# A change to a kernel

A Trainium2 kernel in raw Bass. Each change is traced through the code before it is run; then its result is given, and at the end why.

## The inputs

The reference program's inputs, by name, type and shape:

~~~text
x: float32 [32, 256, 256]
ctx_1024: float32 [32, 77, 256]
L0_xattn_Wk: float32 [256, 256]
L0_xattn_Wv: float32 [256, 256]
L0_xattn_bv: float32 [256]
L0_xattn_Wq: float32 [256, 256]
L0_xattn_bq: float32 [256]
L0_xattn_Wo: float32 [256, 256]
L0_xattn_bo: float32 [256]
L0_ffn_norm_w: float32 [256]
L0_ffn_Wg: float32 [8, 256]
L0_ffn_Wq: float32 [256, 256]
L0_ffn_Wk: float32 [8, 256, 256]
L0_ffn_Wv: float32 [8, 256, 256]
L0_ffn_Wf: float32 [8, 256, 256]
L0_ffn_gnorm_w: float32 [256]
L0_ffn_Wo: float32 [256, 256]
~~~

## The kernel

This version passes the check below. Parts that the changes do not touch are left out, as marked.

~~~python
from contextlib import ExitStack
import concourse.bass as bass
from concourse import mybir
ALU = mybir.AluOpType
ACT = mybir.ActivationFunctionType
F32 = mybir.dt.float32
I32 = mybir.dt.int32
AX = mybir.AxisListType.X
P = 128
B, T, D = 32, 256, 256
K = 77
E, HEADS, HD = 8, 4, 64
TPB = T // P
KT = D // P
NT = B * T // P
EPS = 1e-5
ISQ = D ** -0.5
GN = 1.0 / 8.0
REG = B * T + P
NCH = 2 * B * T // P + E - 1
EVEN = NCH - NCH % 2
PADROW = E * REG
NG = B // 2
TG = 2 * TPB
WPC = KT * E * 3 * D // NG
RW = 2 * D + 4
CB_, CN_, CE_, CU_ = 2 * D, 2 * D + 1, 2 * D + 2, 2 * D + 3
NOUT = B * T + P
def wait(eng, sem, count):
    if isinstance(count, int) and count <= 0:
        return
    eng.wait_ge(sem, count)
def turns(eng, first, lo, hi, last, body, per=2):
    for b in range(first, lo):
        body(b, b % per)
    with eng.Fori(lo // per, hi // per) as i:
        for u in range(per):
            body(i * per + u, u)
    for b in range(hi, last):
        body(b, b % per)
def hold(eng, sem):
    eng.sem_inc(sem, 1)
def within(b, lo, hi):
    return not isinstance(b, int) or lo <= b < hi
def upto(count):
    return min(count, NCH) if isinstance(count, int) else count
def ahead(count):
    return min(count, 2 * NG) if isinstance(count, int) else count
def xattn_gsa_moe(nc, x, ctxT, wk, wq, wv, woT, bqc, bvc, bo, nwc, wqgT, wfkvT, gwc, fwoT, out):
    with ExitStack() as ctx:
        def sb(name, shape, dt=F32):
            return ctx.enter_context(nc.sbuf_tensor(name, shape, dt))
        S = {}
        def sem(*names):
            for n in names:
                S[n] = ctx.enter_context(nc.semaphore(n))
        rows_d = nc.dram_tensor("rows_d", [PADROW + P, RW], F32).ap()
        exp_d = nc.dram_tensor("exp_d", [NOUT, D], F32).ap()
        ps = ctx.enter_context(nc.psum_tensor("ps", [P, 8, 512], F32))
        X1 = sb("X1", [P, NT, D])
        W = sb("W", [P, KT, E * 3 * D])
        GW = sb("GW", [P, KT, D])
        ident = sb("ident", [P, P])
        triM = sb("triM", [P, P])
        triS = sb("triS", [P, P])
        cumT = sb("cumT", [P, P])
        halves = sb("halves", [P, 2])
        ones = sb("ones", [P, P])
        minus = sb("minus", [P, 1])
        mhalf = sb("mhalf", [P, TPB])
        epsc = sb("epsc", [P, 2])
        BNT = sb("BNT", [P, NT, 2])
        D21 = sb("D21", [P, NT])
        vtmp = sb("vtmp", [P, 3, KT])
        gcol = sb("gcol", [P, KT])
        PADR = sb("PADR", [P, RW])
        MACC = sb("MACC", [P, 2, 2, E])
        eoff = sb("eoff", [P, E])
        cio = sb("cio", [P, NCH])
        CNTI = sb("CNTI", [P, E], I32)
        NCI = sb("NCI", [P, E], I32)
        NCF = sb("NCF", [P, E])
        CEND = sb("CEND", [P, E])
        COEF = sb("COEF", [P, E])
        GE = sb("GE", [P, E, NCH])
        ECOL = sb("ECOL", [P, NCH])
        ECOLB = sb("ECOLB", [P, NCH])
        RTAB = sb("RTAB", [P, NCH])
        ETI = sb("ETI", [P, NCH], I32)
        RTI = sb("RTI", [P, NCH], I32)
        PDF = sb("PDF", [P, E])
        PDI = sb("PDI", [P, E], I32)
# ... lines 93 to 100 left out
        WQG = sb("WQG", [P, KT, D + E])
        MS1 = sb("MS1", [P, KT])
        MSN = sb("MSN", [P, KT])
        wrev = sb("wrev", [P, TG, E])
        CTX = sb("CTX", [P, 3, KT, 2, K])
        KQ = sb("KQ", [P, 2, 3, 2, K])
        VO = sb("VO", [P, 2, 2, D])
# ... lines 108 to 111 left out
        XNT = sb("XNT", [P, 2, TPB, KT, P])
        SS = sb("SS", [P, TG, K])
        MX = sb("MX", [P, TG])
        SM = sb("SM", [P, TG, K])
        PR = sb("PR", [P, TG, K + 1])
        RI = sb("RI", [P, TG])
        PT = sb("PT", [K + 1, TG, P])
# ... lines 119 to 123 left out
        ROW = sb("ROW", [P, 3, TG, RW])
        YT = sb("YT", [P, 2, TPB, KT, P])
        AQ = sb("AQ", [P, 2, TPB, D])
        EQ = sb("EQ", [P, 2, TPB, D])
        LQ = sb("LQ", [P, 2, TPB, D])
# ... lines 129 to 131 left out
        KEY = sb("KEY", [P, 2, TG])
        SEL = sb("SEL", [P, 2, TG, E])
        L2 = sb("L2", [P, TG, E])
        LG = sb("LG", [P, TG, E])
        MASK = sb("MASK", [P, 2, 3, E])
        POSK = sb("POSK", [P, 2, TG, E])
        IDF = sb("IDF", [P, 2, TG])
        IDX = sb("IDX", [P, 2, 2 * TG], I32)
        phase.close()
        ctx = keep
        X = sb("X", [P, 2, RW])
        META = sb("META", [P, 2, 6])
        IDO = sb("IDO", [P, 2, 1], I32)
        XT = sb("XT", [P, 2, 4, P])
        AB = sb("AB", [P, 2 * D])
        LN_ = sb("LN_", [P, 2 * D])
        LS = sb("LS", [P, 2, 2 * D])
        SG = sb("SG", [P, D])
        EG = sb("EG", [P, D])
        KV = sb("KV", [P, 2, 2, HEADS, HD])
        DEC = sb("DEC", [P, 2, D])
        EN = sb("EN", [P, D])
        EF = sb("EF", [P, 2, 2, 2])
        SIN = sb("SIN", [P, 2, D])
        SLA = sb("SLA", [P, 2, D])
        KST = sb("KST", [P, 2, 4, P])
        MSK = sb("MSK", [P, 2, P])
        RM = sb("RM", [P, 2, P])
        SEGL = sb("SEGL", [P, 2, 1])
        CONT = sb("CONT", [P, 2, 1])
        FAC = sb("FAC", [P, 2, 2])
        AM = sb("AM", [P, 2, HEADS, P])
        QTM = sb("QTM", [P, 2, 2, P])
        SP_ = sb("SP_", [P, 2, 2, 2, 2, HD])
        ST = sb("ST", [P, 2, 2, 2, HD])
        HK = sb("HK", [P, 2, 2, P])
        OKD = sb("OKD", [P, D])
        MXO = sb("MXO", [P, HEADS])
        SBO = sb("SBO", [P, D])
        EO = sb("EO", [P, D])
        SMO = sb("SMO", [P, HEADS])
        RIN = sb("RIN", [P, 2, HEADS])
        QVG = sb("QVG", [P, D])
        QVGT = sb("QVGT", [P, 2, 2, P])
        QVM = sb("QVM", [P, 2, 2, P])
        TM = sb("TM", [P, 2, HEADS, P])
        OV = sb("OV", [P, 2, D])
        WGT = sb("WGT", [P, 2, 1])
        DEN = sb("DEN", [P, 1])
        OC = W[:, 0, 0:8 * D].rearrange("p (u t d) -> p u t d", u=4, t=TPB)
        SQS = W[:, 0, 18 * D:20 * D].rearrange("p (t d) -> p t d", t=TPB)
        OT = W[:, 1, 4 * D:8 * D].rearrange("p (u t k n) -> p u t k n", u=2, t=TPB, k=KT)
        FO = W[:, 1, 8 * D:16 * D].rearrange("p (u t d) -> p u t d", u=4, t=TPB)
        SQ = sb("SQ", [P, 2, TPB])
        VE3 = sb("VE3", [P, 2, TPB])
        RS3 = sb("RS3", [P, 2, TPB])
        sem("d_w0", "d_w1", "d_w2", "d_W0", "d_W1", "d_x0", "d_x1", "d_x2", "d_c0", "d_c1", "d_c2", "d_pad",
            "d_scat0", "d_scat1", "d_scat2", "d_padw",
            "d_row0", "d_row1", "d_o0", "d_o1", "d_oc0", "d_oc1", "d_oc2", "d_oc3",
            "d_out0", "d_out1", "d_out2", "d_out3")
        sem("iota", "cmem", "csel", "halves", "foldq", "foldw", "foldg", "m_ps", "m1", "m2")
        sem("m1c", "vo_cb", "attn_ps", "bn1", "bn2", "cbcn", "ce", "comb", "d21", "kq", "kq_ps", "lg", "lsq", "macc",
            "mb2", "p", "pT", "pT_ps", "qg_ps", "rank_ps", "ri", "route", "routex", "rowq", "rstd1", "rstd1x", "s_ps",
            "sig2a", "sig2b", "siga", "sigb", "slot", "soft", "stat1", "stat2", "sump", "vo", "vo_ps", "wt", "x1",
            "xnT", "xnT_ps", "xnTx", "y", "yT", "yT_ps", "base", "turn")
        sem("tab", "tables", "zero", "states0", "d_zero", "den", "wgt")
        sem("xT_ps", "xT", "fk_ps", "seg_ps", "v_ps", "ab", "ex", "ln", "ls", "sg", "eg", "kk", "vv", "g_ps",
            "dec", "en", "ef", "sin", "seg", "last", "sla", "kT_ps", "kT", "msk", "rm", "segl",
            "cont", "fac", "a_ps", "am", "qtm", "h_ps", "sp", "st", "hk_ps", "hk", "ok_ps", "okd", "mxo", "sbo",
            "eo", "smo", "rin", "qvg", "qvgT_ps", "qvgT", "qvm", "t_ps", "tm", "ov_ps", "ov", "ido")
        sem("seg2", "seg3", "sq", "ve3", "rs3", "osT_ps", "osT", "fo_ps", "fo")
        block = ctx.enter_context(nc.Block())
        def phase_a_over(eng):
            eng.wait_ge(S["base"], 1)
            for u in range(3):
                eng.wait_ge(S[f"d_scat{u}"], 128 * len(range(u, NG, 3)))
        @block.sync
        def _(sp):
# ... lines 210 to 216 left out
            def load(m):
# ... lines 218 to 226 left out
                if m % 2:
                    e = m // 2
                    wait(sp, S["foldw"], 2 * e - 2)
                    sp.dma_start(W[:, :, e * WPC:(e + 1) * WPC], wfkvT[:, :, e * WPC:(e + 1) * WPC])\
                        .then_inc(S[f"d_W{e % 2}"], 16)
# ... lines 232 to 268 left out
            def batch(b, u):
                if isinstance(b, int):
                    nu = 2 * b - 6
                else:
                    sp.reg_add(used, b, -3)
                    sp.reg_mul(added, used, 2)
                    nu = added
                wait(sp, S["sq"], nu)
                sp.dma_start(OC[:, u], exp_d[bass.ds(b * T, T), :].rearrange("(p t) d -> p t d", t=TPB))\
                    .then_inc(S[f"d_oc{u}"], 16)
            turns(sp, 0, 4, B, B, batch, 4)
        @block.gpsimd
        def _(g):
            i_ = lambda t, pat, base, cm: nc.gpsimd.iota(t, pat, base=base, channel_multiplier=cm,
                                                         allow_small_or_imprecise_dtypes=True).then_inc(S["iota"], 1)
            g.memset(ident[:, :], 0.0).then_inc(S["cmem"], 1)
            g.memset(triM[:, :], 1.0).then_inc(S["cmem"], 1)
            g.memset(triS[:, :], 1.0).then_inc(S["cmem"], 1)
            g.memset(cumT[:, :], GN).then_inc(S["cmem"], 1)
            g.memset(ones[:, :], 1.0).then_inc(S["cmem"], 1)
            g.memset(mhalf[:, :], -0.5).then_inc(S["cmem"], 1)
            g.memset(minus[:, :], -1.0).then_inc(S["cmem"], 1)
            g.memset(epsc[:, 0:1], EPS).then_inc(S["cmem"], 1)
            g.memset(epsc[:, 1:2], EPS * EPS).then_inc(S["cmem"], 1)
            g.wait_ge(S["cmem"], 9)
            sel = lambda t, op, cm, st, fill: g.affine_select(
                out=t, in_=t, compare_op=op, fill=fill, base=0, pattern=[[st, P]], channel_multiplier=cm)\
                .then_inc(S["csel"], 1)
            sel(ident[:, :], ALU.not_equal, 1, -1, 1.0)
            i_(wrev[:, :, :], [[0, TG], [-1, E]], E, 0)
# ... lines 299 to 309 left out
            i_(PADR[:, CN_:CN_ + 1], [[0, 1]], B * T, 1)
            g.wait_ge(S["iota"], 7)
            g.wait_ge(S["zero"], 2)
            g.memset(PADR[:, CU_:CU_ + 1], 0.0).then_inc(S["zero"], 1)
            g.wait_ge(S["m_ps"], 1)
            g.memset(wtmp[:, :, :, :], 0.0).then_inc(S["zero"], 1)
            def pair(i):
                m, on = i - 2, 2 <= i < NG + 2
                if on:
                    wait(g, S[f"d_W{m // 2 % 2}"], 16 * (m // 4 + 1))
                    wp = W[:, m % 2, (m // 2) * WPC:(m // 2 + 1) * WPC]
                    g.tensor_tensor(wp, wp, vtmp[:, 2, m % 2:m % 2 + 1].broadcast_to([P, WPC]), ALU.mult)\
                        .then_inc(S["foldw"], 1)
                m, on = i - 3, 3 <= i < NG + 3
                if on:
# ... lines 325 to 365 left out
            def chunk(c, u):
                def at(k):
                    return c - k, (u + k) % 2, within(c, k, NCH + k)
# ... lines 369 to 375 left out
                        .then_inc(S["seg"], 1)
                m, w, on = at(3)
                if on:
                    wait(g, S["qvgT"], m + 1)
                    wait(g, S["ov_ps"], m - 1)
                    g.tensor_tensor(QVM[:, w], QVGT[:, w],
                                    RM[:, w].unsqueeze(1).broadcast_to([P, 2, P]), ALU.mult).then_inc(S["qvm"], 1)
                m, w, on = at(1)
                if on:
                    wait(g, S["ef"], m + 2)
                    wait(g, S["sp"], m - 1)
                    g.tensor_tensor(FAC[:, w, :], EF[:, 1 - w, :, 1], EF[:, w, :, 0], ALU.mult).then_inc(S["fac"], 1)
                    wait(g, S["sin"], m + 1)
                    wait(g, S["last"], m + 1)
                    wait(g, S["h_ps"], m - 1)
                    hold(g, S["turn"])
                    g.tensor_scalar(SLA[:, w], SIN[:, w], META[:, w, 3:4], 1.0, ALU.mult, ALU.mult)\
                        .then_inc(S["sla"], 1)
                    wait(g, S["ido"], m - 1)
                    hold(g, S["turn"])
                    g.tensor_tensor(META[:, w, 1:2], ECOL[:, bass.ds(m, 1)], X[:, w, CE_:CE_ + 1], ALU.subtract)\
                        .then_inc(S["seg2"], 1)
                    wait(g, S["seg2"], m + 1)
                    hold(g, S["turn"])
                    wait(g, S["wgt"], m - 1)
                    hold(g, S["turn"])
                    g.tensor_scalar(META[:, w, 4:5], META[:, w, 1:2], 0.0, X[:, w, CU_:CU_ + 1], ALU.is_equal, ALU.max)\
                        .then_inc(S["seg3"], 1)
# ... lines 404 to 407 left out
                if on:
# ... lines 409 to 412 left out
                    g.indirect_dma_start(exp_d, bass.IndirectOffsetOnAxis(ap=IDO[:, w, :], axis=0),
                                         OV[:, w, :], None, compute_op=ALU.add).then_inc(S[f"d_o{w}"], 16)
                m, w, on = at(0)
                if on:
# ... lines 417 to 445 left out
            g.wait_ge(S["segl"], 1)
            g.wait_ge(S["ef"], 1)
            g.wait_ge(S["states0"], 3)
            turns(g, 0, 6, EVEN, NCH + 3, chunk)
            def final(b, u):
                w = u % 2
                wait(g, S["fo"], 2 * b - 2)
                wait(g, S["sq"], 2 * b + 2)
                hold(g, S["turn"])
                g.tensor_scalar(VE3[:, w], SQ[:, w], 1.0 / D, EPS, ALU.mult, ALU.add).then_inc(S["ve3"], 1)
                wait(g, S["ve3"], b + 1)
                g.tensor_tensor(RS3[:, w, :], VE3[:, w], mhalf[:, 0:TPB], ALU.pow).then_inc(S["rs3"], 1)
            turns(g, 0, 4, B, B, final, 4)
        @block.tensor
        def _(pe):
            mm = nc.tensor.matmul
            tr = lambda o, i, n=P: nc.tensor.transpose(o, i, ident[0:n, 0:n])
            pe.wait_ge(S["d_w0"], 16 * 7)
            pe.wait_ge(S["csel"], 1)
            for i, (l, r) in enumerate(((0, 1), (2, 3))):
                for cb in range(KT):
# ... lines 467 to 473 left out
            for eb in range(KT):
                last = mm(ps[:, 3, 0:D], vtmp[:, 1, eb:eb + 1].broadcast_to([P, P]), wtmp[:, 3, eb, :],
                          start=(eb == 0), stop=(eb == KT - 1))
            last.then_inc(S["m_ps"], 1)
            pe.wait_ge(S["m1"], 3)
            pe.wait_ge(S["m2"], 2)
            def pair(i):
                m, on = i - 3, 3 <= i < NG + 3
# ... lines 482 to 544 left out
                if on:
# ... lines 546 to 549 left out
                    last.then_inc(S["yT_ps"], 1)
                    wait(pe, S["foldq"], 2)
                    wait(pe, S["yT"], 2 * m + 1)
                    for t in range(TPB):
# ... lines 554 to 567 left out
                if on:
                    wait(pe, S["foldq"], 2)
                    wait(pe, S["yT"], 2 * m + 2)
                    wait(pe, S["rowq"], 2 * m)
# ... lines 572 to 584 left out
                if on:
# ... lines 586 to 589 left out
                    for xb in range(KT):
                        for cb in range(KT):
                            mm(ps[:, 7, 2 * xb * K:2 * (xb + 1) * K], M1[:, cb, xb * P:(xb + 1) * P], cx[:, cb, :],
                               start=(cb == 0), stop=(cb == KT - 1))
                    for cb in range(KT):
                        last = mm(ps[:, 7, 4 * K:6 * K], wb[:, cb:cb + 1].broadcast_to([P, P]), cx[:, cb, :],
                                  start=(cb == 0), stop=(cb == KT - 1))
                    last.then_inc(S["kq_ps"], 1)
            for i in range(NG + 5):
                pair(i)
            pe.wait_ge(S["macc"], 2 * NG)
            pe.wait_ge(S["slot"], 3 * NG)
            mm(ps[:, 3, 0:E], ones[:, :], MACC[:, 0, 0, :], start=True, stop=True).then_inc(S["base"], 1)
            pe.wait_ge(S["tables"], 2)
            pe.wait_ge(S["csel"], 4)
            pe.wait_ge(S["foldw"], NG)
            pe.wait_ge(S["states0"], 3)
            pe.wait_ge(S["halves"], 5)
            nexte = [pe.alloc_register("next0"), pe.alloc_register("next1")]
            def expert(m, w):
                pe.reg_mov(nexte[w], pe.value_load(ETI[0:1, bass.ds(m, 1)], min_val=0, max_val=E - 1))
            def expert_of(w):
                return pe.snap(nexte[w], min_val=0, max_val=E - 1)
            def chunk(c, u):
                def at(k):
                    return c - k, (u + k) % 2, within(c, k, NCH + k)
                m, w, on = at(1)
                if on:
                    wait(pe, S["okd"], m)
                    wait(pe, S["kk"], m + 1)
                    wait(pe, S["sin"], m + 1)
                    for pr in range(2):
                        tr(ps[:, 1, 256 + pr * P:256 + (pr + 1) * P], SIN[:, w, pr * P:(pr + 1) * P])
                    for pr in range(2):
                        last = tr(ps[:, 1, pr * P:(pr + 1) * P], KV[:, w, 0, 2 * pr:2 * pr + 2, :])
                    last.then_inc(S["kT_ps"], 1)
                m, w, on = at(2)
                if on:
                    wait(pe, S["dec"], upto(m + 2))
                    wait(pe, S["qvg"], m + 1)
                    for pr in range(2):
                        last = tr(ps[:, 0, pr * P:(pr + 1) * P], QVG[:, pr * P:(pr + 1) * P])
                    last.then_inc(S["qvgT_ps"], 1)
                m, w, on = at(1)
                if on:
                    wait(pe, S["vv"], m + 1)
                    wait(pe, S["sp"], m + 1)
                    for pr in range(2):
# ... lines 638 to 640 left out
                if on:
                    wait(pe, S["rm"], m)
                    wait(pe, S["msk"], m)
                    wait(pe, S["seg"], m + 1)
                    tr(ps[:, 3, 0:P], META[:, w, 0:1].broadcast_to([P, P])).then_inc(S["seg_ps"], 1)
                m, w, on = at(1)
                if on:
# ... lines 648 to 672 left out
                if on:
                    wait(pe, S["hk"], m)
                    e = expert_of(w)
                    for k in range(KT):
                        last = mm(ps[:, 7, 0:D], XT[:, w, k, :],
                                  W[:, k, bass.ds(e * (3 * D) + 2 * D, D)], start=(k == 0), stop=(k == KT - 1))
                    last.then_inc(S["v_ps"], 1)
                m, w, on = at(-1)
                if on:
                    wait(pe, S["st"], 2 * m - 2)
                    wait(pe, S[f"d_row{w}"], 8 * (m - w) + 16)
                    for k in range(4):
                        last = tr(ps[:, 2, k * P:(k + 1) * P], X[:, w, k * P:(k + 1) * P])
                    last.then_inc(S["xT_ps"], 1)
                m, w, on = at(1)
                if on:
                    wait(pe, S["qtm"], m + 1)
                    wait(pe, S["hk"], m + 1)
                    wait(pe, S["am"], m + 1)
                    for pr in range(2):
                        mm(ps[:, 1, pr * P:(pr + 1) * P], QTM[:, w, pr, :], HK[:, w, pr, :],
                           start=True, stop=True)
                        for h in (2 * pr, 2 * pr + 1):
                            last = mm(ps[:, 1, h * HD:(h + 1) * HD], AM[:, w, h, :],
                                      SIN[:, w, h * HD:(h + 1) * HD], start=False, stop=True,
                                      skip_group_check=True)
                    last.then_inc(S["ok_ps"], 1)
                m, w, on = at(0)
                if on:
                    wait(pe, S["ls"], m + 1)
                    mm(ps[:, 0, 0:D], cumT[:, :], LS[:, w, 0:D], start=True, stop=True)
                    for pr in range(2):
                        last = mm(ps[:, 0, D + 2 * pr:D + 2 * pr + 2], LS[:, w, pr * P:(pr + 1) * P], halves[:, :],
                                  start=True, stop=True)
                    last.then_inc(S["g_ps"], 1)
                m, w, on = at(2)
                if on:
                    wait(pe, S["qvm"], m + 1)
                    wait(pe, S["tm"], m + 1)
                    wait(pe, S["xT"], upto(m + 4))
                    for pr in range(2):
                        mm(ps[:, 2, pr * P:(pr + 1) * P], QVM[:, w, pr, :], SP_[:, w, pr, 1, :, :],
                           start=True, stop=True)
                        for h in (2 * pr, 2 * pr + 1):
                            last = mm(ps[:, 2, h * HD:(h + 1) * HD], TM[:, w, h, :], KV[:, w, 1, h, :],
                                      start=False, stop=True, skip_group_check=True)
                    last.then_inc(S["ov_ps"], 1)
                m, w, on = at(-1)
                if on:
                    wait(pe, S["kk"], m)
                    wait(pe, S["xT"], m + 1)
                    e = expert_of(w)
                    for k in range(KT):
                        last = mm(ps[:, 6, :], XT[:, w, k, :], W[:, k, bass.ds(e * (3 * D), 2 * D)],
                                  start=(k == 0), stop=(k == KT - 1))
                    last.then_inc(S["fk_ps"], 1)
                m, w, on = at(-2)
# ... lines 730 to 733 left out
            turns(pe, -1, 6, EVEN - 2, NCH + 2, chunk)
            pe.wait_ge(S["foldg"], 2)
            def final(b, u):
                w = u % 2
                if within(b, 0, B):
                    wait(pe, S["osT"], b - 1)
                    wait(pe, S[f"d_oc{u}"], 4 * (b - u) + 16)
                    for t in range(TPB):
                        for k in range(KT):
                            last = tr(ps[:, w, (t * KT + k) * P:(t * KT + k + 1) * P], OC[:, u, t, k * P:(k + 1) * P])
                    last.then_inc(S["osT_ps"], 1)
                if within(b, 1, B + 1):
# ... lines 746 to 755 left out
        def _(act):
            A = nc.scalar.activation
            act.preload_act_table_set("natural_log_exp_and_others")
            act.wait_ge(S["m_ps"], 1)
            A(wb[:, :], ps[:, 2, 0:KT], ACT.Copy).then_inc(S["m1"], 1)
            act.wait_ge(S["cmem"], 8)
            act.wait_ge(S["m1c"], 2)
            hold(act, S["turn"])
            for k in range(KT):
                A(M1[:, k, :], ps[:, 0, k * D:(k + 1) * D], ACT.Identity, bias=MSN[:, k:k + 1]).then_inc(S["m1"], 1)
            def pair(i):
                four = lambda ap: ap.rearrange("p (t k n) -> p t k n", t=TPB, k=KT)
# ... lines 768 to 771 left out
                if on:
                    wait(act, S["xnT_ps"], 2 * m + 2)
                    A(XNT[:, 0], four(ps[:, 2, :]), ACT.Copy).then_inc(S["xnT"], 1)
                m, on = i - 4, 4 <= i < NG + 4
                if on:
                    wait(act, S["siga"], 3 * m + 1)
                    A(EQ[:, 0], AQ[:, 0], ACT.Exp, scale=-1.0).then_inc(S["siga"], 1)
                m, on = i, i < NG
                if on:
# ... lines 781 to 793 left out
                if on:
                    wait(act, S["comb"], 2 * m + 1)
                    A(CO2[:, m % 2, :], VE2[:, :], ACT.Exp, scale=-0.5).then_inc(S["comb"], 1)
                m, on = i - 1, 1 <= i < NG + 1
                if on:
                    wait(act, S["rstd1"], m + 1)
                    A(RS1[:, m % 2, :], VE1[:, :], ACT.Exp, scale=-0.5).then_inc(S["rstd1x"], 1)
                m, on = i - 4, 4 <= i < NG + 4
                if on:
                    wait(act, S["lsq"], 2 * m + 1)
                    A(EQ[:, 1], AQ[:, 1], ACT.Exp).then_inc(S["sig2b"], 1)
                m, on = i - 2, 2 <= i < NG + 2
                if on:
# ... lines 807 to 814 left out
                if on:
# ... lines 816 to 827 left out
                    wait(act, S["yT_ps"], 2 * m + 1)
                    A(YT[:, 1], four(ps[:, 1, :]), ACT.Copy).then_inc(S["yT"], 1)
                m, on = i - 4, 4 <= i < NG + 4
                if on:
                    wait(act, S["lsq"], 2 * m + 2)
                    A(EQ[:, 0], AQ[:, 0], ACT.Exp).then_inc(S["sig2a"], 1)
                m, on = i, i < NG
                if on:
                    wait(act, S["xnT_ps"], 2 * m + 1)
                    wait(act, S["s_ps"], 2 * m)
                    A(XNT[:, 1], four(ps[:, 3, :]), ACT.Copy).then_inc(S["xnTx"], 1)
                m, on = i - 1, 1 <= i < NG + 1
                if on:
                    wait(act, S["soft"], 3 * m + 3)
                    A(PR[:, :, 0:K], SM[:, :, :], ACT.Exp, scale=ISQ).then_inc(S["p"], 1)
                m, on = i, i < NG
                if on:
# ... lines 845 to 847 left out
                if on:
                    wait(act, S["yT_ps"], 2 * m + 2)
                    A(YT[:, 0], four(ps[:, 2, :]), ACT.Copy).then_inc(S["yT"], 1)
                m, on = i - 4, 4 <= i < NG + 4
                if on:
                    wait(act, S["d21"], m + 1)
                    A(ROW[:, m % 3, :, CU_], D21[:, m * TG:(m + 1) * TG], ACT.Exp).then_inc(S["wt"], 1)
                m, on = i - 3, 3 <= i < NG + 3
                if on:
                    wait(act, S["qg_ps"], 2 * m + 1)
                    A(AQ[:, 1], ps[:, 0:2, 0:D], ACT.Abs).then_inc(S["sigb"], 1)
                    A(LG[:, TPB:TG, :], ps[:, 0:2, D:D + E], ACT.Copy).then_inc(S["lg"], 1)
                    wait(act, S["sigb"], 3 * m + 1)
                    A(EQ[:, 1], AQ[:, 1], ACT.Exp, scale=-1.0).then_inc(S["sigb"], 1)
                    wait(act, S["sigb"], 3 * m + 2)
                    A(LQ[:, 1], EQ[:, 1], ACT.Ln, bias=1.0).then_inc(S["sigb"], 1)
                    wait(act, S["qg_ps"], 2 * m + 2)
                    A(LG[:, 0:TPB, :], ps[:, 4:6, D:D + E], ACT.Copy).then_inc(S["lg"], 1)
            for i in range(NG + 5):
                pair(i)
            def chunk(c, u):
                def at(k):
                    return c - k, (u + k) % 2, within(c, k, NCH + k)
                m, w, on = at(1)
                if on:
                    wait(act, S["kk"], m)
                    wait(act, S["ls"], m + 1)
                    A(SG[:, :], LS[:, w, D:2 * D], ACT.Exp).then_inc(S["sg"], 1)
                m, w, on = at(0)
                if on:
                    wait(act, S["qtm"], m - 1)
                    wait(act, S["a_ps"], m - 1)
                    wait(act, S["xT_ps"], m + 1)
                    A(XT[:, w], ps[:, 2, :].rearrange("p (k n) -> p k n", k=4), ACT.Copy).then_inc(S["xT"], 1)
                m, w, on = at(1)
                if on:
                    wait(act, S["sin"], m)
                    A(EG[:, :], LS[:, w, 0:D], ACT.Exp, scale=GN).then_inc(S["eg"], 1)
                    wait(act, S["g_ps"], m + 1)
                    A(EN[:, :], ps[:, 0, 0:D], ACT.Exp, scale=-1.0).then_inc(S["en"], 1)
                    wait(act, S["fac"], m)
                    A(EF[:, w], ps[:, 0, D:D + 4].rearrange("p (a b) -> p a b", a=2), ACT.Exp).then_inc(S["ef"], 1)
                    wait(act, S["qvg"], m - 1)
                    A(DEC[:, w], ps[:, 0, 0:D], ACT.Exp).then_inc(S["dec"], 1)
                m, w, on = at(2)
                if on:
                    wait(act, S["smo"], m)
                    wait(act, S["sbo"], m + 1)
                    A(EO[:, :], SBO[:, :], ACT.Exp).then_inc(S["eo"], 1)
                m, w, on = at(1)
                if on:
                    wait(act, S["st"], 2 * m)
                    wait(act, S["ov_ps"], m - 1)
                    wait(act, S["fac"], m + 1)
                    for pr in range(2):
                        last = A(SP_[:, w, pr], ST[:, pr], ACT.Copy, scale=FAC[:, w, pr:pr + 1])
                    last.then_inc(S["sp"], 1)
                    wait(act, S["v_ps"], m + 1)
                    A(KV[:, w, 1, :, :], ps[:, 7, 0:D].rearrange("p (h d) -> p h d", h=HEADS), ACT.Copy)\
                        .then_inc(S["vv"], 1)
                m, w, on = at(0)
                if on:
                    wait(act, S["ln"], m)
                    wait(act, S["fk_ps"], m + 1)
                    A(AB[:, :], ps[:, 6, :], ACT.Abs).then_inc(S["ab"], 1)
                m, w, on = at(1)
                if on:
                    wait(act, S["t_ps"], m - 1)
                    wait(act, S["kT_ps"], m + 1)
                    A(KST[:, w], ps[:, 1, :].rearrange("p (a n) -> p a n", a=4), ACT.Copy).then_inc(S["kT"], 1)
                    wait(act, S["ok_ps"], m - 1)
                    wait(act, S["hk_ps"], m + 1)
                    A(HK[:, w], ps[:, 7, 0:256].rearrange("p (a n) -> p a n", a=2), ACT.Copy).then_inc(S["hk"], 1)
                m, w, on = at(0)
                if on:
                    wait(act, S["ab"], m + 1)
                    A(AB[:, :], AB[:, :], ACT.Exp, scale=-1.0).then_inc(S["ex"], 1)
                    wait(act, S["ls"], m)
                    wait(act, S["ex"], m + 1)
# ... lines 927 to 930 left out
            def final(b, u):
                w = u % 2
                if within(b, 0, B):
                    wait(act, S["fo_ps"], b - 1)
                    wait(act, S["osT_ps"], b + 1)
                    A(OT[:, w], ps[:, w, :].rearrange("p (t k n) -> p t k n", t=TPB, k=KT), ACT.Copy)\
                        .then_inc(S["osT"], 1)
                    wait(act, S["ve3"], b - 1)
# ... lines 939 to 943 left out
                    wait(act, S["fo"], 2 * m + 2)
                    act.dma_start(out[bass.ds(m * T, T), :].rearrange("(p t) d -> p t d", t=TPB), FO[:, v])\
                        .then_inc(S[f"d_out{v}"], 16)
            turns(act, 0, 4, B, B + 3, final, 4)
            for v in range(4):
                act.wait_ge(S[f"d_out{v}"], 16 * B // 4)
        @block.vector
        def _(dve):
            V = nc.vector
            V.memset(halves[0:64, 0:1], GN).then_inc(S["halves"], 1)
            V.memset(halves[64:128, 0:1], 0.0).then_inc(S["halves"], 1)
            V.memset(halves[0:64, 1:2], 0.0).then_inc(S["halves"], 1)
            V.memset(halves[64:128, 1:2], GN).then_inc(S["halves"], 1)
            dve.wait_ge(S["csel"], 4)
            V.tensor_scalar(cumT[0:64, :], cumT[0:64, :], GN, None, ALU.subtract).then_inc(S["halves"], 1)
            dve.wait_ge(S["d_w1"], 16 * 2)
            for k in range(KT):
                V.tensor_scalar(WQG[:, k, :], WQG[:, k, :], vtmp[:, 2, k:k + 1], None, ALU.mult)\
                    .then_inc(S["foldq"], 1)
            dve.wait_ge(S["m_ps"], 1)
            V.tensor_reduce(MS1[:, :], ps[:, 0, :].rearrange("p (k n) -> p k n", k=KT), AX, ALU.add)\
                .then_inc(S["m1c"], 1)
            V.tensor_copy(M2[:, :, :], ps[:, 1, :].rearrange("p (k n) -> p k n", k=KT)).then_inc(S["m2"], 1)
            dve.wait_ge(S["m1c"], 1)
            V.tensor_scalar(MSN[:, :], MS1[:, :], -1.0 / D, None, ALU.mult).then_inc(S["m1c"], 1)
            V.tensor_tensor(CBc[:, :], ps[:, 3, 0:D], bob[:, :], ALU.add).then_inc(S["m2"], 1)
            dve.wait_ge(S["m2"], 2)
            for w in range(2):
                V.tensor_copy(VO[64:P, w], CBc[64:P, :].unsqueeze(1).broadcast_to([P - 64, 2, D]))\
                    .then_inc(S["vo_cb"], 1)
            dve.wait_ge(S["iota"], 7)
            def bc(ap, n):
                return ap.unsqueeze(2).broadcast_to([P, ap.shape[1], n])
            def pair(i):
                lg = LG[:, :, :]
                m, on = i - 4, 4 <= i < NG + 4
                if on:
                    wait(dve, S["sigb"], 3 * m + 3)
                    V.scalar_tensor_tensor(out=AQ[:, 1], in0=ps[:, 0:2, 0:D], scalar=0.0, in1=LQ[:, 1],
                                           op0=ALU.min, op1=ALU.subtract).then_inc(S["lsq"], 1)
                    wait(dve, S["route"], 3 * m + 3)
                    wait(dve, S["ce"], m)
# ... lines 986 to 1005 left out
                if on:
# ... lines 1007 to 1010 left out
                    V.scalar_tensor_tensor(out=AQ[:, 0], in0=ps[:, 4:6, 0:D], scalar=0.0, in1=LQ[:, 0],
                                           op0=ALU.min, op1=ALU.subtract).then_inc(S["lsq"], 1)
                    wait(dve, S["routex"], 10 * m + 3)
                    V.tensor_reduce(M2v[:, :], L2[:, :, :], AX, ALU.max).then_inc(S["routex"], 1)
# ... lines 1015 to 1149 left out
            def step(ins):
                ins.then_inc(S["tab"], 1)
                tab[0] += 1
            def settle():
                dve.wait_ge(S["tab"], tab[0])
# ... lines 1155 to 1193 left out
            V.memset(SEGL[:, 1, :], -1.0).then_inc(S["segl"], 1)
            V.memset(EF[:, 1, :, :], 0.0).then_inc(S["ef"], 1)
            V.memset(CONT[:, :, :], 0.0).then_inc(S["states0"], 1)
            dve.wait_ge(S["segl"], 1)
            dve.wait_ge(S["ef"], 1)
            def chunk(c, u):
                def at(k):
                    return c - k, (u + k) % 2, within(c, k, NCH + k)
                heads = lambda ap: ap.rearrange("p (h m) -> p h m", h=HEADS)
                m, w, on = at(1)
                if on:
                    wait(dve, S["h_ps"], m - 1)
                    wait(dve, S["sg"], m + 1)
                    V.tensor_tensor(KV[:, w, 0, :, :], heads(ps[:, 6, D:2 * D]), heads(SG[:, :]), ALU.mult)\
                        .then_inc(S["kk"], 1)
                m, w, on = at(2)
                if on:
                    wait(dve, S["dec"], m + 1)
                    wait(dve, S["ok_ps"], m + 1)
                    V.tensor_tensor(OKD[:, :], ps[:, 1, 0:D], DEC[:, w], ALU.mult).then_inc(S["okd"], 1)
                    wait(dve, S["okd"], m + 1)
                    V.tensor_reduce(MXO[:, :], heads(OKD[:, :]), AX, ALU.max).then_inc(S["mxo"], 1)
                    wait(dve, S["eo"], m)
                    wait(dve, S["mxo"], m + 1)
                    V.tensor_tensor(heads(SBO[:, :]), heads(OKD[:, :]), bc(MXO[:, :], HD),
                                    ALU.subtract).then_inc(S["sbo"], 1)
                m, w, on = at(1)
                if on:
                    wait(dve, S["sla"], m - 1)
                    wait(dve, S["en"], m + 1)
                    V.scalar_tensor_tensor(out=SIN[:, w], in0=EG[:, :], scalar=1.0, in1=EN[:, :],
                                           op0=ALU.subtract, op1=ALU.mult, reverse0=True).then_inc(S["sin"], 1)
                m, w, on = at(3)
                if on:
# ... lines 1228 to 1241 left out
                if on:
                    wait(dve, S["qvm"], m - 1)
                    wait(dve, S["qtm"], m - 1)
                    wait(dve, S["segl"], m + 1)
                    V.tensor_scalar(RM[:, w], sg, SEGL[:, 1 - w, :], None, ALU.is_equal).then_inc(S["rm"], 1)
                    V.scalar_tensor_tensor(out=MSK[:, w], in0=sg, scalar=META[:, w, 0:1], in1=triM[:, :],
                                           op0=ALU.is_equal, op1=ALU.mult).then_inc(S["msk"], 1)
# ... lines 1249 to 1277 left out
                    wait(dve, S["msk"], m + 1)
                    wait(dve, S["ok_ps"], m - 1)
                    wait(dve, S["a_ps"], m + 1)
                    V.tensor_tensor(AM[:, w].rearrange("p (a b) n -> p b a n", b=2),
                                    ps[:, 0:2, 0:256].rearrange("p b (a n) -> p b a n", a=2),
                                    MSK[:, w].unsqueeze(1).unsqueeze(1).broadcast_to([P, 2, 2, P]), ALU.mult)\
                        .then_inc(S["am"], 1)
                m, w, on = at(0)
                if on:
                    wait(dve, S["g_ps"], m - 1)
                    wait(dve, S["eg"], m - 1)
                    wait(dve, S["ln"], m + 1)
                    V.scalar_tensor_tensor(out=LS[:, w, :], in0=ps[:, 6, :], scalar=0.0, in1=LN_[:, :],
                                           op0=ALU.min, op1=ALU.subtract).then_inc(S["ls"], 1)
                m, w, on = at(2)
                if on:
                    wait(dve, S["ov_ps"], m - 1)
                    wait(dve, S["t_ps"], m + 1)
                    V.tensor_tensor(TM[:, w].rearrange("p (a b) n -> p b a n", b=2),
# ... lines 1297 to 1301 left out
            for k in range(KT):
                V.tensor_scalar(GW[:, k, :], GW[:, k, :], gcol[:, k:k + 1], None, ALU.mult).then_inc(S["foldg"], 1)
            def final(b, u):
                w = u % 2
                if within(b, 2, B + 2):
                    m, v = b - 2, (u + 2) % 4
                    wait(dve, S[f"d_out{v}"], 4 * (m - v))
                    wait(dve, S["rs3"], m + 1)
                    wait(dve, S["fo_ps"], m + 1)
                    for t in range(TPB):
                        V.scalar_tensor_tensor(
                            out=FO[:, v, t, :], in0=ps[:, 2 + w, t * D:(t + 1) * D], scalar=RS3[:, w, t:t + 1],
                            in1=X1[:, bass.ds(m * TPB + t, 1), :].rearrange("p a d -> p (a d)"),
                            op0=ALU.mult, op1=ALU.add).then_inc(S["fo"], 1)
            turns(dve, 0, 8, B, B + 2, final, 4)
_INS = ['x', 'ctxT', 'wk', 'wq', 'wv', 'woT', 'bqc', 'bvc', 'bo', 'nwc', 'wqgT', 'wfkvT', 'gwc', 'fwoT']
def kernel(x, ctx_1024, L0_xattn_Wk, L0_xattn_Wv, L0_xattn_bv, L0_xattn_Wq, L0_xattn_bq, L0_xattn_Wo, L0_xattn_bo,
# ... lines 1319 to 1322 left out
    def col(v):
        return np.asarray(v).reshape(KT, P).T
    fkv = np.concatenate([np.asarray(L0_ffn_Wf), np.asarray(L0_ffn_Wk), np.asarray(L0_ffn_Wv)], axis=1)
    fkv = fkv.transpose(2, 0, 1).reshape(KT, P, E * 3 * D).transpose(1, 0, 2)
    data = {
        'x': np.asarray(x).reshape(B * T, D),
        'ctxT': np.asarray(ctx_1024).reshape(NG, 2, K, KT, P).transpose(0, 4, 3, 1, 2).reshape(NG * P, KT * 2 * K),
        'wk': L0_xattn_Wk, 'wq': L0_xattn_Wq, 'wv': L0_xattn_Wv, 'woT': np.asarray(L0_xattn_Wo).T,
        'bqc': col(L0_xattn_bq), 'bvc': col(L0_xattn_bv), 'bo': L0_xattn_bo, 'nwc': col(L0_ffn_norm_w),
        'wqgT': np.concatenate([np.asarray(L0_ffn_Wq), np.asarray(L0_ffn_Wg)], axis=0).T,
# ... lines 1333 to 1336 left out
    for name in _INS:
        a = np.ascontiguousarray(data[name])
        arrays[f"in_{name}"] = a
        args.append(nc.dram_tensor(f"in_{name}", a.shape, mybir.dt.from_np(a.dtype), kind="ExternalInput").ap())
    args.append(nc.dram_tensor("out_0", (B * T, D), F32, kind="ExternalOutput").ap())
# ... lines 1342 to 1345 left out
~~~

## The check

Each version is built for the chip and then run in the instruction-level simulator with its race detector on. The run must end, and the outputs must be finite and agree with the reference within bounds. A version can fail by a data race, a semaphore race, a deadlock, NaN or inf, wrong values, a read of memory that it has not written, or a refusal by the build. The simulator fills memory that was never written with NaN and refuses most reads of bytes that still belong to an earlier tile.

## Change 1, to the kernel above

~~~diff
--- before.py
+++ after.py
@@ -64,7 +64,6 @@
         triM = sb("triM", [P, P])
         triS = sb("triS", [P, P])
         cumT = sb("cumT", [P, P])
-        halves = sb("halves", [P, 2])
         ones = sb("ones", [P, P])
         minus = sb("minus", [P, 1])
         mhalf = sb("mhalf", [P, TPB])
@@ -160,6 +159,7 @@
         SEGL = sb("SEGL", [P, 2, 1])
         CONT = sb("CONT", [P, 2, 1])
         FAC = sb("FAC", [P, 2, 2])
+        EDGE = sb("EDGE", [P, P])
         AM = sb("AM", [P, 2, HEADS, P])
         QTM = sb("QTM", [P, 2, 2, P])
         SP_ = sb("SP_", [P, 2, 2, 2, 2, HD])
@@ -189,7 +189,7 @@
             "d_scat0", "d_scat1", "d_scat2", "d_padw",
             "d_row0", "d_row1", "d_o0", "d_o1", "d_oc0", "d_oc1", "d_oc2", "d_oc3",
             "d_out0", "d_out1", "d_out2", "d_out3")
-        sem("iota", "cmem", "csel", "halves", "foldq", "foldw", "foldg", "m_ps", "m1", "m2")
+        sem("iota", "cmem", "csel", "mid", "edge0", "edge1", "foldq", "foldw", "foldg", "m_ps", "m1", "m2")
         sem("m1c", "vo_cb", "attn_ps", "bn1", "bn2", "cbcn", "ce", "comb", "d21", "kq", "kq_ps", "lg", "lsq", "macc",
             "mb2", "p", "pT", "pT_ps", "qg_ps", "rank_ps", "ri", "route", "routex", "rowq", "rstd1", "rstd1x", "s_ps",
             "sig2a", "sig2b", "siga", "sigb", "slot", "soft", "stat1", "stat2", "sump", "vo", "vo_ps", "wt", "x1",
@@ -382,15 +382,15 @@
                                     RM[:, w].unsqueeze(1).broadcast_to([P, 2, P]), ALU.mult).then_inc(S["qvm"], 1)
                 m, w, on = at(1)
                 if on:
-                    wait(g, S["ef"], m + 2)
-                    wait(g, S["sp"], m - 1)
-                    g.tensor_tensor(FAC[:, w, :], EF[:, 1 - w, :, 1], EF[:, w, :, 0], ALU.mult).then_inc(S["fac"], 1)
                     wait(g, S["sin"], m + 1)
                     wait(g, S["last"], m + 1)
                     wait(g, S["h_ps"], m - 1)
                     hold(g, S["turn"])
                     g.tensor_scalar(SLA[:, w], SIN[:, w], META[:, w, 3:4], 1.0, ALU.mult, ALU.mult)\
                         .then_inc(S["sla"], 1)
+                    wait(g, S["ef"], m + 2)
+                    wait(g, S["sp"], m - 1)
+                    g.tensor_tensor(FAC[:, w, :], EF[:, 1 - w, :, 1], EF[:, w, :, 0], ALU.mult).then_inc(S["fac"], 1)
                     wait(g, S["ido"], m - 1)
                     hold(g, S["turn"])
                     g.tensor_tensor(META[:, w, 1:2], ECOL[:, bass.ds(m, 1)], X[:, w, CE_:CE_ + 1], ALU.subtract)\
@@ -604,7 +604,7 @@
             pe.wait_ge(S["csel"], 4)
             pe.wait_ge(S["foldw"], NG)
             pe.wait_ge(S["states0"], 3)
-            pe.wait_ge(S["halves"], 5)
+            pe.wait_ge(S["mid"], 1)
             nexte = [pe.alloc_register("next0"), pe.alloc_register("next1")]
             def expert(m, w):
                 pe.reg_mov(nexte[w], pe.value_load(ETI[0:1, bass.ds(m, 1)], min_val=0, max_val=E - 1))
@@ -700,11 +700,7 @@
                 m, w, on = at(0)
                 if on:
                     wait(pe, S["ls"], m + 1)
-                    mm(ps[:, 0, 0:D], cumT[:, :], LS[:, w, 0:D], start=True, stop=True)
-                    for pr in range(2):
-                        last = mm(ps[:, 0, D + 2 * pr:D + 2 * pr + 2], LS[:, w, pr * P:(pr + 1) * P], halves[:, :],
-                                  start=True, stop=True)
-                    last.then_inc(S["g_ps"], 1)
+                    mm(ps[:, 0, 0:D], cumT[:, :], LS[:, w, 0:D], start=True, stop=True).then_inc(S["g_ps"], 1)
                 m, w, on = at(2)
                 if on:
                     wait(pe, S["qvm"], m + 1)
@@ -717,6 +713,11 @@
                             last = mm(ps[:, 2, h * HD:(h + 1) * HD], TM[:, w, h, :], KV[:, w, 1, h, :],
                                       start=False, stop=True, skip_group_check=True)
                     last.then_inc(S["ov_ps"], 1)
+                m, w, on = at(0)
+                if on:
+                    wait(pe, S["edge0"], m + 1)
+                    wait(pe, S["edge1"], m + 1)
+                    tr(ps[:, 4, 0:P], EDGE[:, :]).then_inc(S["g_ps"], 1)
                 m, w, on = at(-1)
                 if on:
                     wait(pe, S["kk"], m)
@@ -883,10 +884,11 @@
                 if on:
                     wait(act, S["sin"], m)
                     A(EG[:, :], LS[:, w, 0:D], ACT.Exp, scale=GN).then_inc(S["eg"], 1)
-                    wait(act, S["g_ps"], m + 1)
+                    wait(act, S["g_ps"], 2 * m + 1)
                     A(EN[:, :], ps[:, 0, 0:D], ACT.Exp, scale=-1.0).then_inc(S["en"], 1)
-                    wait(act, S["fac"], m)
-                    A(EF[:, w], ps[:, 0, D:D + 4].rearrange("p (a b) -> p a b", a=2), ACT.Exp).then_inc(S["ef"], 1)
+                    for pr in range(2):
+                        last = A(EDGE[64 + 32 * pr:96 + 32 * pr, :], ps[96:128, 0, pr * P:(pr + 1) * P], ACT.Exp)
+                    last.then_inc(S["edge1"], 1)
                     wait(act, S["qvg"], m - 1)
                     A(DEC[:, w], ps[:, 0, 0:D], ACT.Exp).then_inc(S["dec"], 1)
                 m, w, on = at(2)
@@ -896,15 +898,20 @@
                     A(EO[:, :], SBO[:, :], ACT.Exp).then_inc(S["eo"], 1)
                 m, w, on = at(1)
                 if on:
+                    edge = ps[:, 4, 0:P].rearrange("p (a n) -> p a n", n=32)
+                    wait(act, S["fac"], m)
+                    wait(act, S["g_ps"], 2 * m + 2)
+                    A(EF[:, w, :, 0], edge[:, 0:2, 0], ACT.Copy)
+                    A(EF[:, w, :, 1], edge[:, 2:4, 31], ACT.Copy).then_inc(S["ef"], 1)
                     wait(act, S["st"], 2 * m)
                     wait(act, S["ov_ps"], m - 1)
+                    wait(act, S["v_ps"], m + 1)
+                    A(KV[:, w, 1, :, :], ps[:, 7, 0:D].rearrange("p (h d) -> p h d", h=HEADS), ACT.Copy)\
+                        .then_inc(S["vv"], 1)
                     wait(act, S["fac"], m + 1)
                     for pr in range(2):
                         last = A(SP_[:, w, pr], ST[:, pr], ACT.Copy, scale=FAC[:, w, pr:pr + 1])
                     last.then_inc(S["sp"], 1)
-                    wait(act, S["v_ps"], m + 1)
-                    A(KV[:, w, 1, :, :], ps[:, 7, 0:D].rearrange("p (h d) -> p h d", h=HEADS), ACT.Copy)\
-                        .then_inc(S["vv"], 1)
                 m, w, on = at(0)
                 if on:
                     wait(act, S["ln"], m)
@@ -950,12 +957,8 @@
         @block.vector
         def _(dve):
             V = nc.vector
-            V.memset(halves[0:64, 0:1], GN).then_inc(S["halves"], 1)
-            V.memset(halves[64:128, 0:1], 0.0).then_inc(S["halves"], 1)
-            V.memset(halves[0:64, 1:2], 0.0).then_inc(S["halves"], 1)
-            V.memset(halves[64:128, 1:2], GN).then_inc(S["halves"], 1)
             dve.wait_ge(S["csel"], 4)
-            V.tensor_scalar(cumT[0:64, :], cumT[0:64, :], GN, None, ALU.subtract).then_inc(S["halves"], 1)
+            V.tensor_scalar(cumT[0:64, :], cumT[0:64, :], GN, None, ALU.subtract).then_inc(S["mid"], 1)
             dve.wait_ge(S["d_w1"], 16 * 2)
             for k in range(KT):
                 V.tensor_scalar(WQG[:, k, :], WQG[:, k, :], vtmp[:, 2, k:k + 1], None, ALU.mult)\
@@ -1213,6 +1216,16 @@
                     V.tensor_tensor(OKD[:, :], ps[:, 1, 0:D], DEC[:, w], ALU.mult).then_inc(S["okd"], 1)
                     wait(dve, S["okd"], m + 1)
                     V.tensor_reduce(MXO[:, :], heads(OKD[:, :]), AX, ALU.max).then_inc(S["mxo"], 1)
+                m, w, on = at(1)
+                if on:
+                    wait(dve, S["en"], m + 1)
+                    wait(dve, S["g_ps"], 2 * m)
+                    for pr in range(2):
+                        last = V.tensor_tensor(EDGE[32 * pr:32 * pr + 32, :], EN[0:32, pr * P:(pr + 1) * P],
+                                               EG[0:32, pr * P:(pr + 1) * P], ALU.mult)
+                    last.then_inc(S["edge0"], 1)
+                m, w, on = at(2)
+                if on:
                     wait(dve, S["eo"], m)
                     wait(dve, S["mxo"], m + 1)
                     V.tensor_tensor(heads(SBO[:, :]), heads(OKD[:, :]), bc(MXO[:, :], HD),
@@ -1284,7 +1297,7 @@
                         .then_inc(S["am"], 1)
                 m, w, on = at(0)
                 if on:
-                    wait(dve, S["g_ps"], m - 1)
+                    wait(dve, S["g_ps"], 2 * m - 2)
                     wait(dve, S["eg"], m - 1)
                     wait(dve, S["ln"], m + 1)
                     V.scalar_tensor_tensor(out=LS[:, w, :], in0=ps[:, 6, :], scalar=0.0, in1=LN_[:, :],
~~~

### Trace

1. The hunks, in order.
 - `halves` buffer removed; `EDGE` [P,P] F32 added (512 bytes a partition against 8).
 - Semaphore `halves` removed; `mid`, `edge0`, `edge1` added.
 - gpsimd `at(1)`: FAC moves behind SLA, before META column 1.
 - PE prologue waits `mid` 1.
 - PE `at(0)`: the two `halves` matmuls into bank 0 columns 256 to 259 go; `g_ps` rises on the cumT matmul.
 - PE after `ov_ps`: waits both edges, transposes EDGE into bank 4 columns 0:128, second `g_ps`.
 - ACT: EN waits `2 * m + 1`; EDGE rows 64:128 are written from `ps[96:128, 0]`; EF is now copied from bank 4.
 - ACT: the `vv` copy moves before `fac` and SP_.
 - DVE prologue: memsets go; cumT raises `mid`.
 - DVE: new `at(1)` block writes EDGE rows 0:64; LS waits `g_ps` at `2 * m - 2`.

2. Same values? cumT starts at GN, and `ALU.subtract` takes GN from rows 0:64. The mask lines are left out; from the name and the kept scan, g[j] = cum[j] - cum[63]. Then g[127] is GN times the sum over rows 64..127, the old column 1. g[0] is minus GN times the sum over rows 1..63, so EN[0] = exp(GN*sum 1..63). EG[0] is exp(GN*LS[0]), and the product is the old column 0.

3. Are the right columns taken from the transpose? EDGE row 0 holds token 0 for pr 0, and row 32 holds it for pr 1. Source rows 96..127 go to rows 64..95 and 96..127, so token 127 sits in rows 95 and 127. The view is a=4, n=32: `edge[:, 0:2, 0]` takes columns 0 and 32, `edge[:, 2:4, 31]` takes 95 and 127. They land in `EF[:, w, :, 0]` and `EF[:, w, :, 1]`, matching the old `a b` layout. The unused rows are finite if g is, so the identity transpose brings in no NaN.

4. Legality. The DVE product has both inputs at partition 0 (same quadrant) and outputs at 0 and 32. ACT reads PSUM partitions 96:128 and writes SBUF at 64 and 96; all starts are multiples of 32. The transpose is F32 into 512 bytes of one bank. ACT reads PSUM and gpsimd reads only SBUF. Nothing here conflicts with an engine's memory access.

5. Can EDGE be overwritten before PE reads it? For chunk m, ACT waits `g_ps` at 2m+1. Counts: g(0)=1, tr(0)=2, g(1)=3, tr(1)=4. At m=1 the wait is 3, which comes after tr(0), because matmuls complete in program order. DVE waits 2m=2, which is tr(0) itself. At m=50 they are 101 and 100. PE reads EDGE only after `edge0` and `edge1` reach m+1. On both engines the increment sits on the second of two writes, and the Trainium skill's ScalarE/VectorE queue is strict FIFO.

6. EN and EG have a new reader. EN(m+1) waits `g_ps` 2m+3, after tr(m), which waited `edge0` m+1. EG(m+1) waits `wait(act, S["sin"], m)` evaluated at m+1, so SIN(m) is done; the EDGE products precede SIN(m) on DVE. The EG read before SIN is covered by `en` m+1, since EG is issued before EN on ACT. Closed by `wait(dve, S["en"], m + 1)`.

7. LS slot: LS(m) overwrites LS(m-2). g(m-2) is increment 2(m-2)+1 = 2m-3, and the wait is 2m-2. `eg` m-1 covers ACT's reads as before. This holds for m=2 (wait 2) and for the last chunk, NCH=135, m=134 (wait 266).

8. Bank 0: after g(m), the next visible bank-0 write is the qvgT transpose with `wait(pe, S["dec"], upto(m + 2))`. DEC follows the EDGE reads on ACT, so both are finished. The write of `am` is waited before g, so DVE's read of bank 0 is over.

9. Who else owns bank 4? The `t_ps` and `h_ps` matmuls and most of TM are left out. If T is in bank 4: at PE trip c, `wait(pe, S["tm"], m + 1)` with m=c-2 precedes the transpose, and the next T belongs to trip c+1, where the early `wait(pe, S["sp"], m + 1)` with m=c follows ACT's EF copies. If h is in bank 4: the xT block at m=c+1 waits `st` 2c, so both ST steps of chunk c-1 are done. Both guesses are covered as long as the unseen matmuls stand after the `sp` wait.

10. EF and FAC. EF(m) overwrites EF(m-2), last read by FAC(m-1); `wait(act, S["fac"], m)` is kept. The initial `ef` is 1, so `wait(g, S["ef"], m + 2)` means chunk m. The increment is on the second copy. The `vv` copy keeps its `ov_ps` wait, as does SP_, plus `st` 2m.

11. Does PE's new wait close a cycle? Trip c of PE waits edges of chunk c.
 - `edge0` is in DVE trip c+1: kk(c) needs sg(c) and an old h_ps; OKD(c-1) needs `ok_ps` c, issued earlier in PE trip c; then `en` c+1.
 - EN(c) is in ACT trip c+1: SG needs ls(c); XT(c+1) needs xT_ps(c+1), earlier in PE trip c, plus qtm and a_ps of chunk c-1; then g(c), also earlier.
 - The old PE already waited kk(c) and xT(c+1) next. At c=0 the counts are edge 1, kk 1, xT 2, all reachable. At c=134 (NCH-1) DVE trip 135 still runs `at(1)`.
 No cycle appears here.

12. FAC now follows SLA, so SP_(c) depends on sin(c) and last(c). sin(c) comes after SBO, which needs eo(c-2), and needs sla(c-2); that is fine. `last` is produced in left-out lines. Question: could it wait on sp(c)? The column appears to derive from the segment row, hence from `seg_ps`. PE issues `seg_ps` behind the `sp` wait of `at(1)`. Its own `at` line is left out, but a fresh `at(1)` line follows it, so it is probably another stage. If it is `at(0)`, seg_ps(c) is issued in PE trip c, before that sp(c) wait. If the production of `last` stood behind a wait on sp(c), that would hang; the printed lines show none. This remains open, not a finding.

13. Fresh names: `mid` is raised once and waited at 1. `edge0` has only DVE as source, `edge1` only ACT, `g_ps` only PE, so no foreign increment can meet these waits. All printed `g_ps` waits were rescaled. Nothing printed still uses `halves`. `EDGE` is 504 bytes a partition larger than `halves`; the full total cannot be formed.

14. Weighing: values, slot reuse, bank 0 and both guesses for bank 4 hold, and no printed cycle exists. The riskiest new access is the EDGE transpose into bank 4, closed by the `tm` and `st` waits before it and `wait(pe, S["sp"], m + 1)` after it. The remaining hazard is a hang through the hidden producer of `last`. The forecast is a pass.

Verdict before the run: it passes the check (chance of passing: 77 in 100).

### Result

The version passed the check.

## Why change 1 passed

A near version failed with a data race:

~~~text
RaceCondition: Serialization hazard (Pool instruction with Q7 core 2 writing SBUF partitions 32-47 then Pool instruction with Q7 core 0 writing SBUF partitions 32-47): the earlier instruction is Pool instruction #257 and engine Pool is only synchronized with Pool instructions through #254 when the current instruction issues; two Q7 cores both reading, or both writing, the same 16 SBUF partitions at the same time can corrupt data and hang the Pool engine (seen on trn2 hardware). Make the Pool engine wait for the earlier instruction's completion before it issues the current one.
Earlier instruction:
[cut]
~~~

From that version to this one:

~~~diff
--- before.py
+++ after.py
@@ -383,9 +383,4 @@
                 m, w, on = at(1)
                 if on:
-                    wait(g, S["en"], m + 1)
-                    for pr in range(2):
-                        last = g.tensor_tensor(EDGE[32 * pr:32 * pr + 32, :], EN[0:32, pr * P:(pr + 1) * P],
-                                               EG[0:32, pr * P:(pr + 1) * P], ALU.mult)
-                    last.then_inc(S["edge0"], 1)
                     wait(g, S["sin"], m + 1)
                     wait(g, S["last"], m + 1)
@@ -723,5 +718,5 @@
                     wait(pe, S["edge0"], m + 1)
                     wait(pe, S["edge1"], m + 1)
-                    tr(ps[:, 0, D:D + P], EDGE[:, :]).then_inc(S["g_ps"], 1)
+                    tr(ps[:, 4, 0:P], EDGE[:, :]).then_inc(S["g_ps"], 1)
                 m, w, on = at(-1)
                 if on:
@@ -904,5 +899,5 @@
                 m, w, on = at(1)
                 if on:
-                    edge = ps[:, 0, D:D + P].rearrange("p (a n) -> p a n", n=32)
+                    edge = ps[:, 4, 0:P].rearrange("p (a n) -> p a n", n=32)
                     wait(act, S["fac"], m)
                     wait(act, S["g_ps"], 2 * m + 2)
@@ -1222,4 +1217,14 @@
                     wait(dve, S["okd"], m + 1)
                     V.tensor_reduce(MXO[:, :], heads(OKD[:, :]), AX, ALU.max).then_inc(S["mxo"], 1)
+                m, w, on = at(1)
+                if on:
+                    wait(dve, S["en"], m + 1)
+                    wait(dve, S["g_ps"], 2 * m)
+                    for pr in range(2):
+                        last = V.tensor_tensor(EDGE[32 * pr:32 * pr + 32, :], EN[0:32, pr * P:(pr + 1) * P],
+                                               EG[0:32, pr * P:(pr + 1) * P], ALU.mult)
+                    last.then_inc(S["edge0"], 1)
+                m, w, on = at(2)
+                if on:
                     wait(dve, S["eo"], m)
                     wait(dve, S["mxo"], m + 1)
~~~

Most at risk is the EDGE product, which moves 32 input partitions to an output starting at partition 32. Here it runs on the Vector engine: `V.tensor_tensor(EDGE[32 * pr:32 * pr + 32, :], ...)`. The waits `en` m+1 and `g_ps` 2m order it against EN and the previous transpose.

The near version issued the same product with `g.tensor_tensor`. In a Pool compute instruction the Q7 cores are counted from the operand's start partition, a settled fact that the message shows. At pr=1 the output starts at 32, so core 0 writes partitions 32-47. In a full-width Pool write starting at 0, core 2 owns those partitions. The message reports exactly this: core 2, then core 0, writing 32-47, with Pool synchronized only through #254 and the earlier write at #257. The later instruction is the pr=1 product: core 0 writes 32-47 only where the output starts at 32, no other printed Pool output does, and the version without it on Pool passes. The text shown does not name the earlier one. The overlap is by partitions, so a different buffer gives no protection.

The printed Pool operands in this version start at partition 0, which keeps the core map constant.

The transpose also moved from bank 0 to bank 4. In bank 0 it could have met ACT's DEC read, since `edge1` rises before DEC. That collision is not run.

The trace in hindsight. The forecast was right. Steps 4 to 6 decided it: legal Vector starts, EDGE reuse held by `g_ps` 2m+1 and 2m, and EN and EG reuse held in turn. Recounted: NCH is 135, the last LS wait is 266, and `EDGE` is 504 bytes a partition larger than `halves`. The trace never asked which Q7 core touches which partitions, nor why EDGE's product sits on the Vector engine or its transpose outside bank 0, so it gives no account of the near failure. Steps 2, 9 and 12 leaned on left-out lines: the mask, the owner of bank 4 and the producer of `last`. The pass settles the feared hang through `last` and bank 4 in the simulator, not on a chip.

To carry over. Check separately which engine still reads the PSUM bank that receives an added transpose.
